# A change to a kernel

A Trainium2 kernel in raw Bass for eight cores. Each change is traced through the code before it is run; then its result is given, and at the end why.

## The inputs

From the reference program:

~~~python
kernel_name = 'mk_seq_postln_d1_jaxref_r4_c762b7'
~~~

The reference program's inputs, by name, type and shape, before any split over the cores:

~~~text
L0_attn_x: float32 [2, 2048, 256]
L0_attn_ln1_g: float32 [256]
L0_attn_ln1_b: float32 [256]
L0_attn_Wq: float32 [256, 1024]
L0_attn_Wk: float32 [256, 1024]
L0_attn_Wv: float32 [256, 1024]
L0_attn_Wo: float32 [1024, 256]
L0_attn_ln2_g: float32 [256]
L0_attn_ln2_b: float32 [256]
L0_attn_Wf1: float32 [256, 1024]
L0_attn_Wf2: float32 [1024, 256]
L0_ffn_q_w: float32 [256, 256]
L0_ffn_q_b: float32 [256]
L0_ffn_k_w: float32 [256, 128]
L0_ffn_k_b: float32 [128]
L0_ffn_v_w: float32 [256, 128]
L0_ffn_v_b: float32 [128]
L0_ffn_o_w: float32 [256, 256]
L0_ffn_o_b: float32 [256]
L0_ffn_router_w: float32 [256, 8]
L0_ffn_router_b: float32 [8]
L0_ffn_w1: float32 [8, 256, 512]
L0_ffn_b1: float32 [8, 512]
L0_ffn_w2: float32 [8, 512, 256]
L0_ffn_b2: float32 [8, 256]
~~~

## The kernel

This version passes the check below. Parts that the changes do not touch are left out, as marked.

~~~python
from contextlib import ExitStack
import concourse.bass as bass
from concourse import mybir
F32 = mybir.dt.float32
BF16 = mybir.dt.bfloat16
U32 = mybir.dt.uint32
F32R = mybir.dt.float32r
ACT = mybir.ActivationFunctionType
ALU = mybir.AluOpType
AX = mybir.AxisListType
P = 128
B, T, D = 2, 2048, 256
ST = 512
NT = ST // P
STEPS = T // ST
CORES = B * STEPS
DC = D // P
H = 16
DH = 64
PAIRS = H // 2
DF = 1024
FC = DF // P
# ... lines 23 to 29 stand in the diff
EPS_LN = 1e-5
EPS_DEN = 1e-6
def identity_matrix(eng, tile, done):
    eng.memset(tile, 0.0).then_inc(done, 1)
    eng.wait_ge(done, 1)
    eng.affine_select(out=tile, in_=tile, compare_op=ALU.not_equal, fill=1.0, base=0,
                      pattern=[[-1, P]], channel_multiplier=1).then_inc(done, 1)
class Steps:
    def __init__(self, sem):
        self.sem, self.n = sem, 0
    def mark(self, instruction):
        self.n += 1
        instruction.then_inc(self.sem, 1)
def linear_attention_stage(nc, a, scratch, x3_own):
    ctx = ExitStack()
    with ctx:
        def sb(name, shape, dt=F32):
            return ctx.enter_context(nc.sbuf_tensor(name, shape, dt))
        def bank(name):
            return ctx.enter_context(nc.psum_tensor(name, [P, 512], F32))
        def sem(name):
            return ctx.enter_context(nc.semaphore(name))
        wk, wq, wv = (sb(n, [P, 2, DC, H * DH], F32R) for n in ("wk", "wq", "wv"))
# ... lines 53 to 55 left out
        qw, kw, vw = (sb(n, [P, DC, LAT]) for n in ("qw", "kw", "vw"))
        ln1g, ln1b, ln2g, ln2b = (sb(n, [P, DC]) for n in ("ln1g", "ln1b", "ln2g", "ln2b"))
        qb, kb = sb("qb", [LAT, 1]), sb("kb", [LAT, 1])
        vb = sb("vb", [P, LAT])
        ident = sb("ident", [P, P])
# ... lines 61 to 66 left out
        feat_parts = sb("feat_parts", [P, 2, DC, ST], F32R)
# ... lines 68 to 75 left out
        ex = sb("ex", [P, 2, ST])
        feat = ex
        qT = sb("qT", [P, PAIRS, ST])
        kT = sb("kT", [P, PAIRS, ST])
        work = sb("work", [P, 8, ST])
        att = work[:, 0:4, :].rearrange("p f (h s) -> p (f h) s", s=P)
        o_rows = [work[:, 2 * half + 1, :] for half in range(2)]
        kt = work[:, 4:6, :].rearrange("p f (h d) -> p (f h) d", d=DH)
# ... lines 84 to 90 stand in the diff
        hidden_parts = sb("hidden_parts", [P, 2, 2, ST], F32R)
        vt = sb("vt", [P, H, DH + 1])
        den = sb("den", [P, 2, 2, 4])
        state = sb("state", [P, PAIRS, 2, DH + 1])
# ... lines 95 to 101 stand in the diff
        Z = A + KQ
        QUERY_BANKS = Z + Z
        def query_bank(g, n):
            return NUM[n] if g == 0 and n < 2 else QUERY_BANKS[n]
        HIDDEN_BANKS = Z
        V2 = KQ[1]
        num_den = ctx.enter_context(nc.psum_tensor("num_den", [P, 1024], F32))
        NUM = [num_den[:, 512 * o:512 * o + 512] for o in range(2)]
# ... lines 110 to 117 left out
        made = sem("made")
# ... lines 119 to 132 left out
        o_ready, o_turned, o_taken = sem("o_ready"), sem("o_turned"), sem("o_taken")
        hidden_full, hidden_ready = sem("hidden_full"), sem("hidden_ready")
        ffn_full, ffn_taken = sem("ffn_full"), sem("ffn_taken")
        v2_full, v2_taken = sem("v2_full"), sem("v2_taken")
        proj_full, proj_taken = sem("proj_full"), sem("proj_taken")
        dve = sem("dve")
        parts_ready = sem("parts_ready")
# ... lines 140 to 146 stand in the diff
        K_EARLY = 5
        block = ctx.enter_context(nc.Block())
        def by_chunk(t):
            return t.rearrange("(c p) n -> p c n", p=P)
        def staged(i):
            return kT[:, 4 * i:4 * i + 4, :].rearrange("p (c o) s -> p c (o s)", c=DC)
        xs = a["L0_attn_x"].rearrange("(n p) d -> p n d", p=P)
        @block.sync
        def _(sp):
# ... lines 156 to 159 left out
            sp.dma_start(wo[:, :, :], by_chunk(a["L0_attn_Wo"])).then_inc(w_ld, 16)
            for dst, name in ((kw, "L0_ffn_k_w"), (vw, "L0_ffn_v_w")):
                sp.dma_start(dst[:, :, :], by_chunk(a[name])).then_inc(w_ld, 16)
            q_cols = by_chunk(a["L0_ffn_q_w"]).rearrange("p c (h d) -> p c h d", h=H)
            for c in range(DC):
                sp.dma_start(qw[:, c, :].rearrange("p (h d) -> p h d", h=H), q_cols[:, c, :, 0:KPH]).then_inc(w_ld, 16)
# ... lines 166 to 187 stand in the diff
            pool.memset(minus_half[:, :], -0.5).then_inc(made, 1)
            pool.wait_ge(made, 1)
            pool.memset(ident[:, :], 0.0).then_inc(made, 1)
            pool.wait_ge(made, 2)
            pool.affine_select(out=ident[:, :], in_=ident[:, :], compare_op=ALU.not_equal, fill=1.0, base=0,
                               pattern=[[-1, P]], channel_multiplier=1).then_inc(made, 1)
# ... lines 194 to 206 left out
            def split_late(i, w, name):
                src = by_chunk(a[name])
                n = w.shape[2] // 2
                for half in range(2):
                    rows = slice(half * n, half * n + n)
                    stage = x3[:, :, :].rearrange("p t d -> p (t d)").rearrange("p (c k) -> p c k", c=n)
                    pool.dma_start(stage, src[:, rows, :]).then_inc(late_ld, 16)
                    loaded.n += 16
                    pool.wait_ge(late_ld, loaded.n)
                    for k in range(2):
                        part = (slice(None), slice(k * 512, k * 512 + 512)) if n == 1 else (slice(2 * k, 2 * k + 2), slice(None))
                        high, low = (w[:, m, rows, :][:, part[0], part[1]] for m in range(2))
                        pool.tensor_copy(high, stage[:, part[0], part[1]]).then_inc(late_split[i], 1)
                        pool.wait_ge(late_split[i], 4 * half + 2 * k + 1)
                        pool.tensor_tensor(low, stage[:, part[0], part[1]], high, ALU.subtract).then_inc(late_split[i], 1)
# ... lines 222 to 228 left out
            def body(g, first, last):
# ... lines 230 to 239 left out
                root1(1, slice(0, NT - 1), 2 * g + 1)
                root1(1, slice(NT - 1, NT), 2 * g + 2)
                add_input(g)
            root(0, 0)
            pool.memset(causal[:, :], 1.0).then_inc(made, 1)
            pool.wait_ge(made, 4)
            pool.affine_select(out=causal[:, :], in_=causal[:, :], compare_op=ALU.is_ge, fill=0.0, base=0,
                               pattern=[[1, P]], channel_multiplier=-1).then_inc(made, 1)
            pool.wait_ge(made, 5)
            for g in range(STEPS):
                body(g, g == 0, g == STEPS - 1)
            root1(2, slice(0, NT - 1), STEPS)
            root1(2, slice(NT - 1, NT), STEPS + 1)
        W_ALL = 16 * 5
        @block.vector
        def _(v):
            own = Steps(dve)
            def split_input(i, half):
                w = (wk, wq)[i]
                cols = slice(512 * half, 512 * half + 512)
                v.wait_ge(in_ld[i], 16)
                for c in range(DC):
                    v.tensor_copy(w[:, 0, c, cols], staged(i)[:, c, cols]).then_inc(in_split[i], 1)
                v.wait_ge(in_split[i], 4 * half + 2)
                for c in range(DC):
                    v.tensor_tensor(w[:, 1, c, cols], staged(i)[:, c, cols], w[:, 0, c, cols],
                                    ALU.subtract).then_inc(in_split[i], 1)
            def split_feat(g, c):
# ... lines 268 to 270 left out
                own.mark(v.tensor_copy(feat_parts[:, 0, c, :], feat[:, c, :]))
                v.wait_ge(dve, own.n)
                v.tensor_tensor(feat_parts[:, 1, c, :], feat[:, c, :], feat_parts[:, 0, c, :], ALU.subtract).then_inc(feat_split, 1)
            def statistics(k, g, src):
                for t in range(NT):
                    own.mark(v.bn_stats(stats[:, t, :], src(t)))
                v.wait_ge(dve, own.n)
                for t in range(NT):
                    own.mark(v.bn_aggr(meanvar[:, t, :], stats[:, t, :]))
                v.wait_ge(dve, own.n)
                v.tensor_scalar(var_eps[:, :], meanvar[:, :, 1], EPS_LN, None, ALU.add).then_inc(var_ready[k], 1)
            def normalise(k, g, src, dst):
                v.wait_ge(rstd_ready[k], g + 1)
                for t in range(NT):
                    v.tensor_scalar(dst[:, t, :], src(t), meanvar[:, t, 0:1], rstd[:, t:t + 1],
                                    ALU.subtract, ALU.mult).then_inc(norm_ready[k], 1)
            def statistics1(k, tiles, source, counts):
                for t in tiles:
                    v.wait_ge(source, counts(t))
                    own.mark(v.bn_stats(stats1[:, t, :], y_tile(t)))
                v.wait_ge(dve, own.n)
                for t in tiles:
                    own.mark(v.bn_aggr(meanvar1[:, t, :], stats1[:, t, :]))
                v.wait_ge(dve, own.n)
                cols = slice(tiles[0], tiles[-1] + 1)
                v.tensor_scalar(var_eps1[:, cols], meanvar1[:, cols, 1], EPS_LN, None, ALU.add).then_inc(var_ready[k], 1)
            def residual_statistics(g, tiles):
                statistics1(1, tiles, u_taken, lambda t: g * U_USES + (3 * t + 3 if t < NT - 1 else U_USES))
            def normalise1(k, tiles, done):
                v.wait_ge(rstd_ready[k], done)
                for t in tiles:
                    v.tensor_scalar(x3[:, t, :], y_tile(t), meanvar1[:, t, 0:1], rstd1[:, t:t + 1],
                                    ALU.subtract, ALU.mult).then_inc(norm_ready[k], 1)
# ... lines 304 to 306 left out
            def phi_queries(g, n):
                v.wait_ge(q_exp, g * PAIRS + n + 1)
                v.scalar_tensor_tensor(qT[:, n, :], query_bank(g, n)[:, :], 0.0, ex[:, n % 2, :], ALU.max, ALU.add).then_inc(q_phi, 1)
            def mask(g, ch, q):
# ... lines 311 to 313 left out
                v.tensor_tensor(att[:, 8 * (q // 2) + q % 2:8 * (q // 2) + 8:2, :], KQ[q % 2][:, :].rearrange("p (h s) -> p h s", h=4),
                                causal[:, :].rearrange("p (o s) -> p o s", o=1).broadcast_to([P, 4, P]), ALU.mult).then_inc(masked, 1)
            def update(g, ch, half, use):
                v.wait_ge(u_full, g * U_USES + use + 1)
                pairs = slice(4 * half, 4 * half + 4)
                for o in range(2):
                    rows = slice(o * DH, (o + 1) * DH)
                    add = v.tensor_tensor(state[rows, pairs, o, :], state[rows, pairs, o, :],
                                          U[rows, 0:4 * (DH + 1)].rearrange("p (i w) -> p i w", i=4), ALU.add)
                add.then_inc(u_taken, 1)
            def divide(g, ch, half):
# ... lines 325 to 330 left out
                own.mark(v.tensor_scalar(den[:, half, :, :], outs[:, :, :, DH], EPS_DEN, None, ALU.max))
                v.wait_ge(dve, own.n)
                own.mark(v.reciprocal(den[:, half, :, :], den[:, half, :, :]))
                v.wait_ge(dve, own.n)
                v.tensor_tensor(o_rows[half].rearrange("p (b h d) -> p b h d", b=2, h=4), outs[:, :, :, 0:DH],
                                den[:, half, :, :].rearrange("p b (h w) -> p b h w", w=1).broadcast_to([P, 2, 4, DH]),
# ... lines 337 to 342 left out
            def next_values(g):
                v.wait_ge(v2_full, g + 1)
                if g:
                    v.wait_ge(v_stored, 16 * g)
                v.tensor_tensor(vst[:, :, :], V2[:, :].rearrange("p (t n) -> p t n", t=NT),
                                vb[:, :].rearrange("p (o n) -> p o n", o=1).broadcast_to([P, NT, LAT]), ALU.add).then_inc(v2_taken, 1)
# ... lines 349 to 361 stand in the diff
                mine = own_step[:, g:g + 1]
                if g == 0:
                    v.tensor_scalar(x3_own[:, :, :], x3[:, :, :], mine, None, ALU.mult).then_inc(own_added, 1)
                else:
                    v.wait_ge(own_added, g)
                    v.scalar_tensor_tensor(x3_own[:, :, :], x3[:, :, :], mine, x3_own[:, :, :],
                                           ALU.mult, ALU.add).then_inc(own_added, 1)
            def split_feat2(g):
                for c in range(DC):
                    v.wait_ge(norm_taken[1], g * DC + c + 1)
                    own.mark(v.tensor_copy(feat2_parts[:, 0, c, :], feat2[:, c, :]))
                    v.wait_ge(dve, own.n)
                    v.tensor_tensor(feat2_parts[:, 1, c, :], feat2[:, c, :], feat2_parts[:, 0, c, :],
# ... lines 375 to 382 stand in the diff
                own.mark(v.tensor_copy(high, gelu[j % 3]))
                v.wait_ge(dve, own.n)
                v.tensor_tensor(low, gelu[j % 3], high,
                                ALU.subtract).then_inc(hidden_split, 1)
            def x_tile(t):
                return x_norm[:, t, :]
# ... lines 389 to 398 left out
            def body(g, first, last):
# ... lines 400 to 405 left out
                if first:
                    v.wait_ge(made, 5)
# ... lines 408 to 467 left out
                        if n == PAIRS - 2 and not first:
                            split_others(g - 1)
                for j in range(FC):
                    split_hidden(g, j)
                    if j == 2 and last:
                        split_first(g - 1)
# ... lines 474 to 480 stand in the diff
            normalise(0, 0, x_tile, xn)
            split_input(0, 0)
            for c in range(DC):
                split_feat(0, c)
            split_input(0, 1)
            for n in range(PAIRS):
# ... lines 487 to 505 left out
        def _(s):
# ... lines 507 to 509 left out
            s.dma_start(qb[:, :], a["L0_ffn_q_b"].rearrange("(h e d) -> h e d", h=H, e=2)[:, 0, :]
# ... lines 511 to 513 left out
            s.dma_start(vb[:, :], a["L0_ffn_v_b"].rearrange("(o n) -> o n", o=1).broadcast_to([P, LAT])).then_inc(small_ld, 16)
# ... lines 515 to 532 left out
            def take_projection(g, bias):
# ... lines 534 to 536 left out
                s.activation(proj[:, g // STEPS, :], A[g // STEPS][:, :], ACT.Identity, bias=bias[:, :]).then_inc(proj_taken, 1)
# ... lines 538 to 599 left out
        def _(pe):
            def turn(blocks, full, into=TR):
                for i, block_in in enumerate(blocks):
                    last = pe.transpose(into[:, i * P:(i + 1) * P], block_in, ident[:, :])
# ... lines 604 to 619 left out
            def pair_projection(w, n, into, full):
                split_project(into[:, :], lambda i, c: w[:, i, c, n * P:(n + 1) * P],
# ... lines 622 to 662 left out
            def scores(g, ch, half):
# ... lines 664 to 667 left out
                for i in range(4):
                    pair = 4 * half + i
                    for o in range(2):
                        rows = slice(o * DH, (o + 1) * DH)
                        last = pe.matmul(KQ[o][:, i * P:(i + 1) * P], kT[rows, pair, ch * P:(ch + 1) * P],
                                         qT[rows, pair, ch * P:(ch + 1) * P], start=True, stop=True)
# ... lines 674 to 688 left out
            def output_pair(g, ch, half, i):
# ... lines 690 to 700 left out
                into = NUM[i // 2][:, (i % 2) * 2 * (DH + 1):(i % 2 + 1) * 2 * (DH + 1)]
                pe.matmul(into, qT[:, pair, ch * P:(ch + 1) * P], state[:, pair, :, :].rearrange("p o w -> p (o w)"),
                          start=True, stop=False)
                for o in range(2):
                    last = pe.matmul(into[:, o * (DH + 1):(o + 1) * (DH + 1)], att[:, 2 * pair + o, :], vt[:, 2 * pair + o, :],
# ... lines 706 to 730 left out
            def next_values(g):
                pe.wait_ge(norm_taken[2], g * DC + DC)
                for t in range(NT):
                    for c in range(DC):
                        last = pe.matmul(V2[:, t * LAT:(t + 1) * LAT], feat3[:, c, t * P:(t + 1) * P], vw[:, c, :],
# ... lines 736 to 744 left out
            def body(g, first, last):
# ... lines 746 to 817 left out
                def hidden_out(j):
# ... lines 819 to 823 left out
                    for t in range(NT):
                        for k, (h, w) in enumerate(((0, 0), (0, 1), (1, 0))):
                            last_mm = pe.matmul(FFN[t], hidden_parts[:, j % 2, h, t * P:(t + 1) * P], wf2[:, w, j, :],
# ... lines 827 to 840 left out
            pe.wait_ge(made, 3)
# ... lines 842 to 851 left out
            for c in range(DC):
                turn_norm(2, STEPS - 1, c, x3)
            pe.wait_ge(own_added, STEPS)
            for c in range(DC):
                turn_norm(3, 0, c, x3_own)
            next_keys(STEPS - 1, STEPS * 8)
# ... lines 858 to 878 stand in the diff
    sums = max(h - 3, 0) + (1 if h >= 3 and u >= SUMMED_AFTER else 0)
    return h * UNITS + u + turns + sums
def turn_slot(h):
    return raw_slot(h + 1, TURNED_AFTER) - 1 if h < H - 1 else raw_slot(H - 1, UNITS - 1) + 1
def sum_slot(h):
    return raw_slot(h + 3, SUMMED_AFTER) - 1 if h < H - 3 else turn_slot(H - 1) + 1 + h - (H - 3)
class ExpertConstants:
    def __init__(self, nc, ctx):
        def sb(name, shape, dt=F32):
            return ctx.enter_context(nc.sbuf_tensor(name, shape, dt))
# ... lines 889 to 891 left out
        self.ident = sb("c_ident", [P, P])
        self.iota_i, self.iota = sb("iota_i", [P, E], mybir.dt.int32), sb("iota", [P, E])
        self.minus_half = sb("c_minus_half", [P, 1])
        self.ao = sb("ao", [LAT, ST])
        self.ld = ctx.enter_context(nc.semaphore("c_ld"))
        self.made = ctx.enter_context(nc.semaphore("c_made"))
        self.LD = 16 * (5 + NT)
def load_expert_constants(sp, a, ec):
    sp.dma_start(ec.ow[:, :], a["L0_ffn_o_w"][0:LAT, :]).then_inc(ec.ld, 16)
    sp.dma_start(ec.rw[:, :, :], a["L0_ffn_router_w"].rearrange("(c p) e -> p c e", p=P)).then_inc(ec.ld, 16)
    sp.dma_start(ec.b2[:, :], a["L0_ffn_b2"]).then_inc(ec.ld, 16)
    sp.dma_start(ec.ob[:, :], a["L0_ffn_o_b"].rearrange("(c p) -> p c", p=P),
                 allow_slow_non_contiguous=True).then_inc(ec.ld, 16)
    sp.dma_start(ec.b1[:, :, :], a["L0_ffn_b1"].rearrange("e (j p) -> p e j", p=P),
                 allow_slow_non_contiguous=True).then_inc(ec.ld, 16)
    for t in range(NT):
        sp.dma_start(ec.rb[:, t, :], a["L0_ffn_router_b"].rearrange("(o n) -> o n", o=1).broadcast_to([P, E])).then_inc(ec.ld, 16)
def make_expert_constants(pool, ec):
    pool.iota(ec.iota_i[:, :], pattern=[[1, E]], base=0, channel_multiplier=0).then_inc(ec.made, 1)
    pool.wait_ge(ec.made, 3)
    pool.tensor_copy(ec.iota[:, :], ec.iota_i[:, :]).then_inc(ec.made, 1)
    pool.memset(ec.minus_half[:, :], -0.5).then_inc(ec.made, 1)
    pool.wait_ge(ec.made, 5)
    pool.wait_ge(ec.ld, ec.LD)
def softmax_attention_stage(nc, a, scratch, w1, w2, ec):
    ctx = ExitStack()
    with ctx:
        def sb(name, shape, dt=F32):
            return ctx.enter_context(nc.sbuf_tensor(name, shape, dt))
        def ps(name, shape, dt=F32):
# ... lines 922 to 936 stand in the diff
        ao_rows = w_in[:, (E - 2) % 2, 0, :].rearrange("p (t h d) -> p t h d", t=NT, h=H)
        shares = sb("shares", [P, H, NT, 1])
        S1 = [ps(f"raw{i}", [P, 1024]) for i in range(2)]
# ... lines 940 to 945 stand in the diff
        w_split = sem("w_split")
# ... lines 947 to 976 stand in the diff
                elif e == 1:
                    sp.wait_ge(v_set, 2)
                sp.dma_start(w_in[:, e % 2, 0:2, :], a["L0_ffn_w1"][e].rearrange("(c p) n -> p c n", p=P)).then_inc(w_ld[e % 2], 16)
                sp.dma_start(w_in[:, e % 2, 2:4, :].rearrange("p i (j d) -> p (i j) d", d=D),
                             a["L0_ffn_w2"][e].rearrange("(j p) d -> p j d", p=P)).then_inc(w_ld[e % 2], 16)
            load_stack(0)
            sp.dma_start(v_in, scratch["v"]).then_inc(v_ld, 16)
            for h in range(1, SETS):
                load_stack(h)
            load_weights(0)
            load_expert_constants(sp, a, ec)
            load_weights(1)
            for h in range(H):
                load_shift(h)
                if h + SETS - 1 < H and h:
                    load_stack(h + SETS - 1)
                if h >= 2 and h % 2 == 0 and h // 2 + 1 < E:
# ... lines 994 to 999 stand in the diff
            pool.affine_select(out=ec.ident[:, :], in_=ec.ident[:, :], compare_op=ALU.not_equal, fill=1.0, base=0,
                               pattern=[[-1, P]], channel_multiplier=1).then_inc(ec.made, 1)
            pool.wait_ge(v_set, 1)
            pool.wait_ge(v_ld, 16)
            pool.tensor_copy(v_all[:, :, :, 0:KPH].rearrange("p c h d -> p (c h) d"),
                             v_in.rearrange("p c (h d) -> p (c h) d", d=KPH)).then_inc(v_set, 1)
            pool.memset(pick[:, :], 0.0).then_inc(picked, 1)
            for q in range(PARTIALS):
                pool.wait_ge(picked, q + 1)
                pool.affine_select(out=pick[:, :], in_=pick[:, :], compare_op=ALU.not_equal, fill=1.0, base=-q * VM,
                                   pattern=[[-1, VW]], channel_multiplier=1).then_inc(picked, 1)
            def split_weights(n):
                e, u = divmod(n, FOUR)
                if u == 0:
                    pool.wait_ge(w_ld[e % 2], 32 * (e // 2 + 1))
                w = w1[:, e, u, :, :] if u < 2 else w2[:, e, u - 2, :, :]
                pool.tensor_copy(w[:, 0, :], w_in[:, e % 2, u, :]).then_inc(w_split, 1)
# ... lines 1017 to 1029 stand in the diff
                upto = min(E * FOUR, (h + 1) * E * FOUR // (H - 1))
                for n in range(done, upto):
                    split_weights(n)
                done = upto
# ... lines 1034 to 1039 stand in the diff
                n = raw_slot(h, u)
                v.wait_ge(slot_full, n + 1)
                v.tensor_reduce(tops[:, h % 2, half, tile:tile + 1], S1[n % 2][:, :], axis=AX.X, op=ALU.max).then_inc(slot_taken, 1)
# ... lines 1043 to 1052 stand in the diff
                v.tensor_copy(sums[:, h, :, :], S1[n % 2][:, 0:NT * VW].rearrange("p (t w) -> p t w", t=NT)).then_inc(slot_taken, 1)
            def weigh_outputs(heads, count, done):
                v.wait_ge(slot_taken, sum_slot(heads.stop - 1) + 1)
                v.reciprocal(shares[:, heads, :, :], sums[:, heads, :, KPH:VW]).then_inc(shares_ready, 1)
                v.wait_ge(shares_ready, done)
                v.tensor_tensor(ao_rows[:, :, heads, :].rearrange("p t h d -> p h t d"), sums[:, heads, :, 0:KPH],
                                shares[:, heads, :, :].broadcast_to([P, count, NT, KPH]), ALU.mult).then_inc(ao_ready, 1)
            for h in range(H):
                for u in range(UNITS):
                    if h and u == TURNED_AFTER:
                        take_rows(h - 1)
# ... lines 1064 to 1069 stand in the diff
            v.wait_ge(w_split, (E - 1) * UNIT_SPLITS)
            weigh_outputs(slice(0, H - 1), H - 1, 1)
            take_sums(H - 1)
            weigh_outputs(slice(H - 1, H), 1, 2)
            v.wait_ge(ao_turned, 1)
            v.tensor_copy(ec.ao[:, :], AO_TURNED[:, :]).then_inc(av_clear, 1)
            v.wait_ge(av_clear, 2)
        @block.scalar
        def _(s):
            def take_output(h):
                s.wait_ge(av_quad, (h + 1) * QUADS)
                if h >= 2:
                    s.wait_ge(slot_full, sum_slot(h - 2) + 1)
                s.activation(av_out[:, h % 2, :], AV[:, :], ACT.Copy).then_inc(av_taken, 1)
            for r in range(H * KEY_TILES):
                s.wait_ge(shifted_full, r + 1)
                if r >= PT:
                    s.wait_ge(av_quad, (r - PT) // PARTIALS + 1)
                s.activation(pt[:, r % PT, :], S2[r % SHIFT_BANKS][:, :], ACT.Exp, scale=KPH ** -0.5).then_inc(exp_done, 1)
                if r % KEY_TILES == 2 and r >= KEY_TILES:
                    take_output(r // KEY_TILES - 1)
            take_output(H - 1)
        @block.tensor
        def _(pe):
            def free_slot(n):
                if n >= 2:
                    pe.wait_ge(slot_taken, n - 1)
                return S1[n % 2]
            def raw(h, u):
                tile, half = divmod(u, 2)
                if u == 0:
# ... lines 1101 to 1119 stand in the diff
                if h == 0:
                    pe.wait_ge(picked, PARTIALS + 1)
                for t in range(NT):
                    last = pe.matmul(into[:, t * VW:(t + 1) * VW], av_out[:, h % 2, t * P:(t + 1) * P], pick[:, :],
                                     start=True, stop=True)
                last.then_inc(slot_full, 1)
            def ahead(i):
                h, u = divmod(i, UNITS)
                if h < H:
                    raw(h, u)
                if 1 <= h <= H and u == TURNED_AFTER - 1:
                    turn_tops(h - 1)
                if 3 <= h <= H + 1 and u == SUMMED_AFTER - 1:
                    sum_parts(h - 3)
            def shifted(r):
# ... lines 1135 to 1147 stand in the diff
                if k == 0:
                    pe.wait_ge(av_clear, 1)
                    pe.wait_ge(v_set, 2)
                if quad == 0 and h:
                    pe.wait_ge(av_taken, h)
# ... lines 1153 to 1161 stand in the diff
            shifted(1)
            for k in range(H * QUADS):
                at = k * PARTIALS
                shifted(at + 2)
                ahead(LEAD + 2 * k)
                shifted(at + 3)
                if k:
                    weigh(k - 1)
                shifted(at + 4)
                ahead(LEAD + 2 * k + 1)
                shifted(at + 5)
# ... lines 1173 to 1178 stand in the diff
def experts_stage(nc, scratch, ec, x3, w1, w2, out):
    ctx = ExitStack()
    with ctx:
        def sb(name, shape, dt=F32):
            return ctx.enter_context(nc.sbuf_tensor(name, shape, dt))
        def bank(name):
            return ctx.enter_context(nc.psum_tensor(name, [P, 512], F32))
        def sem(name):
            return ctx.enter_context(nc.semaphore(name))
        ow, rw, ob, b1, rb, b2 = ec.ow, ec.rw, ec.ob, ec.b1, ec.rb, ec.b2
        ident, iota, minus_half = ec.ident, ec.iota, ec.minus_half
        aoT = ec.ao
        moe, res = sb("moe", [P, NT, D]), sb("res", [P, NT, D])
        mlaT = sb("mlaT", [P, DC, ST])
        mla_parts = sb("mla_parts", [P, 2, DC, ST], F32R)
# ... lines 1194 to 1203 left out
        combT = sb("combT", [E, ST])
        gelu = sb("gelu", [P, 2, ST])
        h1 = sb("h1", [P, 2, 2, EC, ST], F32R)
# ... lines 1207 to 1240 left out
        def _(v):
            own = Steps(dve)
            def step(instruction):
                own.mark(instruction)
                v.wait_ge(dve, own.n)
            def by_expert(column):
                return column.rearrange("p (t o) -> p t o", o=1).broadcast_to([P, NT, E])
            def split(high, low, src, done):
                step(v.tensor_copy(high, src))
                v.tensor_tensor(low, src, high, ALU.subtract).then_inc(done, 1)
# ... lines 1251 to 1259 left out
            def route():
                v.wait_ge(logits_full, 1)
                step(v.tensor_tensor(logits[:, :, :], R[:, 0:NT * E].rearrange("p (t e) -> p t e", t=NT), rb[:, :, :], ALU.add))
                step(v.tensor_reduce(small[:, :], logits[:, :, :], axis=AX.X, op=ALU.max))
                v.tensor_tensor(logits[:, :, :], logits[:, :, :], by_expert(small[:, :]), ALU.subtract).then_inc(logits_ready, 1)
                v.wait_ge(exp_ready, 1)
                step(v.tensor_reduce(small[:, :], probs[:, :, :], axis=AX.X, op=ALU.add))
                step(v.reciprocal(small[:, :], small[:, :]))
                own.mark(v.tensor_tensor(probs[:, :, :], probs[:, :, :], by_expert(small[:, :]), ALU.mult))
                v.wait_ge(dve, own.n)
                for t in range(NT):
                    own.mark(v.max(best[:, t, :], probs[:, t, :]))
                v.wait_ge(dve, own.n)
                for t in range(NT):
                    own.mark(v.max_index(best_at[:, t, :], best[:, t, :], probs[:, t, :]))
                step(v.tensor_tensor(weight_sum[:, :], best[:, :, 0], best[:, :, 1], ALU.add))
                step(v.tensor_scalar(weight_sum[:, :], weight_sum[:, :], 1e-8, None, ALU.add))
                own.mark(v.tensor_copy(at_f[:, :, :], best_at[:, :, 0:2]))
                step(v.reciprocal(weight_sum[:, :], weight_sum[:, :]))
                for k in range(2):
                    own.mark(v.tensor_tensor(weight[:, :, k], best[:, :, k], weight_sum[:, :], ALU.mult))
                v.wait_ge(dve, own.n)
                for t in range(NT):
                    for k in range(2):
                        own.mark(v.tensor_scalar(chosen[:, k, t, :], iota[:, :], at_f[:, t, k:k + 1], weight[:, t, k:k + 1],
                                                 ALU.is_equal, ALU.mult))
                v.wait_ge(dve, own.n)
# ... lines 1287 to 1314 left out
            def normalise(t):
                v.wait_ge(rstd_ready, t + 1)
                v.tensor_scalar(res[:, t, :], res[:, t, :], meanvar[:, t, 0:1], rstd[:, t:t + 1],
                                ALU.subtract, ALU.mult).then_inc(res_ready, 1)
# ... lines 1319 to 1353 left out
        def _(pe):
# ... lines 1355 to 1376 left out
            def turn_weights():
                pe.wait_ge(comb_ready, 1)
                for t in range(NT):
                    last = pe.transpose(CT[0:E, t * P:(t + 1) * P], comb[:, t, :], ident[:, :])
# ... lines 1381 to 1399 left out
                hidden(e)
                expert_out(e - 1)
                if e == BIAS_AT - 1:
                    turn_weights()
                if e == BIAS_AT:
                    second_biases()
# ... lines 1406 to 1414 stand in the diff
        with (
            nc.sbuf_tensor("w1", [P, E, DC, 2, EF], F32R) as w1,
            nc.sbuf_tensor("w2", [P, E, 2, 2, EF], F32R) as w2,
            ExitStack() as small,
        ):
            ec = ExpertConstants(nc, small)
            softmax_attention_stage(nc, a, scratch, w1, w2, ec)
            experts_stage(nc, scratch, ec, x3_own, w1, w2, out)
# ... lines 1423 to 1425 left out
def kernel(**inputs):
# ... lines 1427 to 1431 left out
    aps = {name: nc.dram_tensor(f"in_{name}", weights[f"in_{name}"].shape, F32, kind="ExternalInput").ap()
           for name in _WEIGHTS}
    aps["L0_attn_x"] = nc.dram_tensor("in_x", [T, D], F32, kind="ExternalInput").ap()
    aps["own_step"] = nc.dram_tensor("in_own_step", [P, STEPS], F32, kind="ExternalInput").ap()
    out = nc.dram_tensor("out", [ST, D], F32, kind="ExternalOutput").ap()
# ... lines 1437 to 1439 left out
    for core in range(CORES):
        batch, step = divmod(core, STEPS)
# ... lines 1442 to 1445 left out
    return np.concatenate([r.results[core]["out"] for core in range(CORES)]).reshape(B, T, D)
~~~

## The check

Each version is built for the chip and then run in the instruction-level simulator with its race detector on. The run must end, and the outputs must be finite and agree with the reference within bounds. A version can fail by a data race, a semaphore race, a deadlock, NaN or inf, wrong values, a read of memory that it has not written, or a refusal by the build. The simulator fills memory that was never written with NaN and refuses most reads of bytes that still belong to an earlier tile.

## Change 1, to the kernel above

~~~diff
--- before.py
+++ after.py
@@ -23,7 +23,7 @@
 LAT = D // 2
 KPH = LAT // H
 VW = KPH + 1
-PARTS = 2
+PARTS = 3
 E = 8
 EF = 2 * D
 EC = EF // P
@@ -84,7 +84,7 @@
         oT = work[:, 6:8, :].rearrange("p f (h s) -> p (f h) s", s=P)
         gelu = [work[:, i, :] for i in (0, 1, 3)]
         vst = work[:, 2, :].rearrange("p (t n) -> p t n", t=NT)
-        proj = work[:, 4:7:2, :]
+        proj, rest = work[:, 4:7:2, :], work[:, 5:8:2, :]
         feat2 = work[:, 6:8, :]
         feat3 = x_norm[:, :, :].rearrange("p t d -> p (t d)").rearrange("p (c s) -> p c s", c=DC)
         feat2_parts = sb("feat2_parts", [P, 2, DC, ST], F32R)
@@ -95,7 +95,7 @@
         x1 = sb("x1", [P, NT, D])
         y = x1
         x3 = sb("x3", [P, NT, D])
-        parts = [sb("parts", [P, PARTS, ST], F32R)[:, :, :], qT[:, 0:PARTS, :].bitcast(F32R)]
+        parts = [sb("parts", [P, PARTS, ST], BF16)[:, :, :], qT[:, 0:PARTS, 0:ST // 2].bitcast(BF16)]
         A = [bank("acc0"), bank("acc1")]
         TR = bank("turn")
         KQ = [bank("kq0"), bank("kq1")]
@@ -140,7 +140,6 @@
         own_added = sem("own_added")
         skip_ready = sem("skip_ready")
         parts_stored, v_stored = sem("parts_stored"), sem("v_stored")
-        ones_made, ones_stored = sem("ones_made"), sem("ones_stored")
         U_USES = 3 * NT
         FFN = [bank[:, 0:D] for bank in (NUM[0], NUM[1], U, TR)]
         SMALL = 16 * 8
@@ -166,22 +165,17 @@
             def store_values(g):
                 sp.wait_ge(v2_taken, g + 1)
                 sp.dma_start(scratch["v"][:, g * NT:(g + 1) * NT, :], vst[:, :, :]).then_inc(v_stored, 16)
-            sp.wait_ge(ones_made, 1)
-            minus_ones = hidden_parts[:, :, :, :].rearrange("p a b s -> p (a b s)").bitcast(F32)
-            sp.dma_start(scratch["k"][:, STACKED, :, :], minus_ones).then_inc(ones_stored, 16)
-            sp.dma_start(scratch["q"][:, STACKED, :, :], minus_ones[:, 0:ST]).then_inc(ones_stored, 16)
             for g in range(STEPS + 1):
                 if g < STEPS - 1:
                     store_values(g)
                 sp.wait_ge(parts_ready, g + 1)
-                for j in range(STACKED):
-                    if g < STEPS:
-                        sp.dma_start(scratch["k"][:, j, :, g * ST:(g + 1) * ST], parts[0][:, K_ROWS[j], :].bitcast(F32)).then_inc(parts_stored, 16)
-                    else:
-                        sp.dma_start(scratch["q"][:, j, :, :], parts[1][:, Q_ROWS[j], :].bitcast(F32)).then_inc(parts_stored, 16)
+                if g < STEPS:
+                    for i in range(PARTS):
+                        sp.dma_start(scratch["k"][:, i, :, g * ST:(g + 1) * ST], parts[0][:, i, :]).then_inc(parts_stored, 16)
+                else:
+                    sp.dma_start(scratch["q"], parts[1]).then_inc(parts_stored, 16)
             store_values(STEPS - 1)
-            sp.wait_ge(ones_stored, 16 * 2)
-            sp.wait_ge(parts_stored, 16 * STACKED * (STEPS + 1))
+            sp.wait_ge(parts_stored, 16 * (PARTS * STEPS + 1))
             sp.wait_ge(v_stored, 16 * STEPS)
         @block.gpsimd
         def _(pool):
@@ -349,13 +343,17 @@
             def split_first(g):
                 v.wait_ge(proj_taken, g + 1)
                 if 0 < g < STEPS:
-                    v.wait_ge(parts_stored, 16 * STACKED * g)
+                    v.wait_ge(parts_stored, 16 * PARTS * g)
                 place = g // STEPS
                 own.mark(v.tensor_copy(parts[place][:, 0, :], proj[:, place, :]))
+                v.wait_ge(dve, own.n)
+                own.mark(v.tensor_tensor(rest[:, place, :], proj[:, place, :], parts[place][:, 0, :], ALU.subtract))
             def split_others(g):
                 place = g // STEPS
                 v.wait_ge(dve, own.n)
-                v.tensor_tensor(parts[place][:, 1, :], proj[:, place, :], parts[place][:, 0, :],
+                own.mark(v.tensor_copy(parts[place][:, 1, :], rest[:, place, :]))
+                v.wait_ge(dve, own.n)
+                v.tensor_tensor(parts[place][:, 2, :], rest[:, place, :], parts[place][:, 1, :],
                                 ALU.subtract).then_inc(parts_ready, 1)
             def keep_own(g):
                 v.wait_ge(norm_ready[2], g * NT + NT)
@@ -375,8 +373,6 @@
                                     ALU.subtract).then_inc(feat2_split, 1)
             def split_hidden(g, j):
                 v.wait_ge(hidden_ready, g * FC + j + 1)
-                if g == 0 and j == 0:
-                    v.wait_ge(ones_stored, 16 * 2)
                 if j >= 2:
                     v.wait_ge(hidden_used, g * (FC - 1) + j - 1)
                 high, low = (hidden_parts[:, j % 2, i, :] for i in range(2))
@@ -474,7 +470,6 @@
                     if j == 3 and last:
                         split_others(g - 1)
             v.memset(vt[:, :, DH:DH + 1], 1.0).then_inc(set_up, 1)
-            v.memset(hidden_parts[:, :, :, :].bitcast(F32), -1.0).then_inc(ones_made, 1)
             v.memset(state[:, :, :, :], 0.0).then_inc(set_up, 1)
             v.wait_ge(x_first_ld, 16)
             statistics(0, 0, x_tile)
@@ -858,21 +853,19 @@
             own_queries()
             next_values(STEPS - 1)
 KEY_TILES = T // P
-RG = 32
-GROUPS = P // RG
 UNITS = 2 * NT
 VM = 32
 PARTIALS = P // VM
 QUADS = KEY_TILES // PARTIALS
 SETS = 4
 FOUR = 4
-PT = 10
+PT = 8
 SHIFT_BANKS = 3
-K_ROWS, Q_ROWS = (0, 1, 0), (0, 0, 1)
-STACKED = len(K_ROWS)
-RAW_ROWS = STACKED * KPH
+STACK = PARTS * PARTS * KPH
+ROWS = 96
+TWO_MINUS_ONES = -(1 + 0xBF80 / 2 ** 23)
 LEAD = UNITS + 6
-TURNED_AFTER = 2
+TURNED_AFTER = 4
 SUMMED_AFTER = 6
 def raw_slot(h, u):
     turns = max(h - 1, 0) + (1 if h and u >= TURNED_AFTER else 0)
@@ -922,15 +915,18 @@
             return ctx.enter_context(nc.psum_tensor(name, shape, dt))
         def sem(name):
             return ctx.enter_context(nc.semaphore(name))
-        qs = sb("qs", [P, SETS, ST], F32R)
-        ks = sb("ks", [P, SETS, ST], F32R)
+        qs = sb("qs", [P, SETS, ST], BF16)
+        ks = sb("ks", [P, SETS, T], BF16)
         v_all = sb("v_all", [P, KEY_TILES, H, VW])
         w_in = sb("w_in", [P, 2, FOUR, 512])
         v_in = w_in[:, 1, :, :].rearrange("p i (c n) -> p (i c) n", n=LAT)
         pt = sb("pt", [P, PT, ST])
         tops = sb("tops", [P, 2, 2, NT])
-        top = sb("top", [NT, 2, P])
-        top_rows = sb("top_rows", [NT, 2, 2, P], F32R)
+        top = sb("top", [P, 2, NT])
+        rest = sb("rest", [P, NT])
+        top_parts = sb("top_parts", [P, PARTS, NT], BF16)
+        top_rows = sb("top_rows", [PARTS * NT, 2, P], BF16)
+        identb = sb("identb", [P, P], BF16)
         av_out = sb("av_out", [P, 2, ST])
         pick = sb("pick", [P, VW])
         sums = sb("sums", [P, H, NT, VW])
@@ -940,6 +936,8 @@
         S2 = [ps(f"shifted{i}", [P, 512]) for i in range(SHIFT_BANKS)]
         AV = ps("av", [P, 512])
         AO_TURNED = S2[0]
+        def turned_rows(n):
+            return S1[n % 2][0:PARTS * NT, 0:P // 2].bitcast(BF16)
         stack_ld = [sem(f"stack_ld{h}") for h in range(H)]
         shift_ld = [sem(f"shift_ld{i}") for i in range(2)]
         w_ld = [sem(f"b_w_ld{i}") for i in range(2)]
@@ -947,30 +945,31 @@
         picked, av_clear = sem("picked"), sem("av_clear")
         v_ld, v_set = sem("v_ld"), sem("v_set")
         slot_full, slot_taken = sem("slot_full"), sem("slot_taken")
-        rows_high, rows_ready = sem("rows_high"), sem("rows_ready")
+        tops_max, tops_split, tops_ready = sem("tops_max"), sem("tops_split"), sem("tops_ready")
+        k_minus, q_clear, b_made = sem("k_minus"), sem("q_clear"), sem("b_made")
         shifted_full, exp_done = sem("shifted_full"), sem("exp_done")
         av_quad, av_taken = sem("av_quad"), sem("av_taken")
         shares_ready, ao_ready, ao_turned = sem("shares_ready"), sem("ao_ready"), sem("ao_turned")
         block = ctx.enter_context(nc.Block())
         STACK_LD = 16 * 2
-        SHIFT_LD = 16 * 2 * GROUPS
         UNIT_SPLITS = 2 * FOUR
         @block.sync
         def _(sp):
             def load_stack(h):
                 if h >= SETS:
                     sp.wait_ge(shifted_full, (h - SETS + 1) * KEY_TILES)
-                sp.dma_start(qs[:, h % SETS, :].bitcast(F32), scratch["q"][h].rearrange("j d s -> (j d) s")
-                             .rearrange("(o r) s -> o r s", o=1).broadcast_to([GROUPS, RG, ST])).then_inc(stack_ld[h], 16)
-                sp.dma_start(ks[:, h % SETS, :].bitcast(F32), scratch["k"][h].rearrange("j d (g s) -> g (j d) s", g=GROUPS))\
-                  .then_inc(stack_ld[h], 16)
+                else:
+                    sp.wait_ge(q_clear, 2)
+                sp.dma_start(qs[0:STACK, h % SETS, :], scratch["q"][h * KPH:(h + 1) * KPH, :, :].rearrange("d j s -> (d j) s")
+                             .rearrange("(o r) s -> o r s", o=1).broadcast_to([PARTS, PARTS * KPH, ST])).then_inc(stack_ld[h], 16)
+                if 0 < h < SETS:
+                    sp.wait_ge(k_minus, h)
+                sp.dma_start(ks[0:STACK, h % SETS, :], scratch["k"][h].rearrange("i d t -> (i d) t")
+                             .rearrange("r (o t) -> r o t", o=1).broadcast_to([PARTS * KPH, PARTS, T])).then_inc(stack_ld[h], 16)
             def load_shift(h):
-                sp.wait_ge(rows_ready, h + 1)
-                for g in range(GROUPS):
-                    for i in range(2):
-                        row = g * RG + RAW_ROWS + i
-                        sp.dma_start(qs[row:row + 1, h % SETS, :].rearrange("o (t s) -> o t s", s=P).bitcast(F32),
-                                     top_rows[:, h % 2, i, :].bitcast(F32)).then_inc(shift_ld[h % 2], 16)
+                sp.wait_ge(slot_taken, turn_slot(h) + 1)
+                sp.dma_start(qs[STACK:STACK + PARTS, h % SETS, :].rearrange("r (t s) -> r t s", s=P),
+                             top_rows[:, h % 2, :]).then_inc(shift_ld[h % 2], 16)
             def load_weights(e):
                 if e >= 2:
                     sp.wait_ge(w_split, (e - 1) * UNIT_SPLITS)
@@ -994,6 +993,13 @@
                     load_weights(h // 2 + 1)
         @block.gpsimd
         def _(pool):
+            for i in range(1, SETS):
+                pool.memset(ks[64:ROWS, i, :].bitcast(F32), TWO_MINUS_ONES).then_inc(k_minus, 1)
+            pool.wait_ge(k_minus, SETS - 1)
+            pool.memset(identb[:, :], 0.0).then_inc(b_made, 1)
+            pool.wait_ge(b_made, 1)
+            pool.affine_select(out=identb[:, :], in_=identb[:, :], compare_op=ALU.not_equal, fill=1.0, base=0,
+                               pattern=[[-1, P]], channel_multiplier=1).then_inc(b_made, 1)
             pool.memset(v_all[:, :, :, :], 1.0).then_inc(v_set, 1)
             pool.memset(ec.ident[:, :], 0.0).then_inc(ec.made, 1)
             pool.wait_ge(ec.made, 1)
@@ -1017,13 +1023,16 @@
                 pool.wait_ge(w_split, n * 2 + 1)
                 pool.tensor_tensor(w[:, 1, :], w_in[:, e % 2, u, :], w[:, 0, :], ALU.subtract).then_inc(w_split, 1)
             def split_tops(h):
-                pool.wait_ge(slot_taken, turn_slot(h) + 1)
-                if h >= 2:
-                    pool.wait_ge(shift_ld[h % 2], h // 2 * SHIFT_LD)
-                high, low = (top_rows[:, h % 2, i, :] for i in range(2))
-                pool.tensor_copy(high, top[:, h % 2, :]).then_inc(rows_high, 1)
-                pool.wait_ge(rows_high, h + 1)
-                pool.tensor_tensor(low, top[:, h % 2, :], high, ALU.subtract).then_inc(rows_ready, 1)
+                pool.wait_ge(tops_max, h + 1)
+                if h:
+                    pool.wait_ge(slot_full, turn_slot(h - 1) + 1)
+                pool.tensor_copy(top_parts[:, 0, :], top[:, h % 2, :]).then_inc(tops_split, 1)
+                pool.wait_ge(tops_split, 3 * h + 1)
+                pool.tensor_tensor(rest[:, :], top[:, h % 2, :], top_parts[:, 0, :], ALU.subtract).then_inc(tops_split, 1)
+                pool.wait_ge(tops_split, 3 * h + 2)
+                pool.tensor_copy(top_parts[:, 1, :], rest[:, :]).then_inc(tops_split, 1)
+                pool.wait_ge(tops_split, 3 * h + 3)
+                pool.tensor_tensor(top_parts[:, 2, :], rest[:, :], top_parts[:, 1, :], ALU.subtract).then_inc(tops_ready, 1)
             done = 0
             for h in range(H):
                 split_tops(h)
@@ -1034,6 +1043,8 @@
             make_expert_constants(pool, ec)
         @block.vector
         def _(v):
+            v.memset(ks[64:ROWS, 0, :].bitcast(F32), TWO_MINUS_ONES).then_inc(q_clear, 1)
+            v.memset(qs[64:ROWS, :, :].bitcast(F32), 0.0).then_inc(q_clear, 1)
             v.memset(AV[:, :], 0.0).then_inc(av_clear, 1)
             def maxima(h, u):
                 tile, half = divmod(u, 2)
@@ -1043,10 +1054,14 @@
             def take_rows(h):
                 n = turn_slot(h)
                 if h >= 2:
-                    v.wait_ge(rows_ready, h - 1)
+                    v.wait_ge(shift_ld[h % 2], h // 2 * 16)
                 v.wait_ge(slot_full, n + 1)
-                v.tensor_reduce(top[:, h % 2, :], S1[n % 2][0:NT, 0:2 * P].rearrange("t (f s) -> t s f", f=2),
-                                axis=AX.X, op=ALU.max).then_inc(slot_taken, 1)
+                v.tensor_copy(top_rows[:, h % 2, :], turned_rows(n)).then_inc(slot_taken, 1)
+            def larger_tops(h):
+                v.wait_ge(slot_taken, raw_slot(h, UNITS - 1) + 1)
+                if h >= 2:
+                    v.wait_ge(tops_ready, h - 1)
+                v.tensor_tensor(top[:, h % 2, :], tops[:, h % 2, 0, :], tops[:, h % 2, 1, :], ALU.max).then_inc(tops_max, 1)
             def take_sums(h):
                 n = sum_slot(h)
                 v.wait_ge(slot_full, n + 1)
@@ -1064,6 +1079,7 @@
                     if h >= 3 and u == SUMMED_AFTER:
                         take_sums(h - 3)
                     maxima(h, u)
+                larger_tops(h)
             take_rows(H - 1)
             take_sums(H - 3)
             take_sums(H - 2)
@@ -1101,19 +1117,14 @@
                     pe.wait_ge(stack_ld[h], STACK_LD)
                 into = free_slot(raw_slot(h, u))
                 for part in range(2):
-                    g = 2 * half + part
-                    rows = slice(g * RG, g * RG + RAW_ROWS)
-                    last = pe.matmul(into[:, part * 512:(part + 1) * 512], qs[rows, h % SETS, tile * P:(tile + 1) * P],
-                                     ks[rows, h % SETS, :], start=True, stop=True)
+                    cols = slice((2 * half + part) * 512, (2 * half + part + 1) * 512)
+                    last = pe.matmul(into[:, part * 512:(part + 1) * 512], qs[0:ROWS, h % SETS, tile * P:(tile + 1) * P],
+                                     ks[0:ROWS, h % SETS, cols], start=True, stop=True)
                 last.then_inc(slot_full, 1)
             def turn_tops(h):
-                pe.wait_ge(slot_taken, raw_slot(h, UNITS - 1) + 1)
-                into = free_slot(turn_slot(h))
-                if h == 0:
-                    pe.wait_ge(ec.made, 2)
-                for half in range(2):
-                    last = pe.transpose(into[0:NT, half * P:(half + 1) * P], tops[:, h % 2, half, :], ec.ident[:, :])
-                last.then_inc(slot_full, 1)
+                pe.wait_ge(tops_ready, h + 1)
+                free_slot(turn_slot(h))
+                pe.transpose(turned_rows(turn_slot(h)), top_parts[:, :, :].rearrange("p i t -> p (i t)"), identb[:, :]).then_inc(slot_full, 1)
             def sum_parts(h):
                 pe.wait_ge(av_taken, h + 1)
                 into = free_slot(sum_slot(h))
@@ -1135,13 +1146,11 @@
                 if r >= H * KEY_TILES:
                     return
                 h, c = divmod(r, KEY_TILES)
-                i, g = divmod(c, GROUPS)
                 if c == 0:
-                    pe.wait_ge(shift_ld[h % 2], (h // 2 + 1) * SHIFT_LD)
+                    pe.wait_ge(shift_ld[h % 2], (h // 2 + 1) * 16)
                 if r >= SHIFT_BANKS:
                     pe.wait_ge(exp_done, r - SHIFT_BANKS + 1)
-                rows = slice(g * RG, g * RG + RAW_ROWS + 2)
-                pe.matmul(S2[r % SHIFT_BANKS][:, :], ks[rows, h % SETS, i * P:(i + 1) * P], qs[rows, h % SETS, :],
+                pe.matmul(S2[r % SHIFT_BANKS][:, :], ks[0:ROWS, h % SETS, c * P:(c + 1) * P], qs[0:ROWS, h % SETS, :],
                           start=True, stop=True).then_inc(shifted_full, 1)
             def weigh(k):
                 h, quad = divmod(k, QUADS)
@@ -1153,9 +1162,10 @@
                 for q in range(PARTIALS):
                     r = k * PARTIALS + q
                     pe.wait_ge(exp_done, r + 1)
-                    last = pe.matmul(AV[q * VM:q * VM + VW, :], v_all[:, q * (T // GROUPS // P) + quad, h, :],
+                    last = pe.matmul(AV[q * VM:q * VM + VW, :], v_all[:, quad * PARTIALS + q, h, :],
                                      pt[:, r % PT, :], start=(quad == 0), stop=(quad == QUADS - 1))
                 last.then_inc(av_quad, 1)
+            pe.wait_ge(b_made, 2)
             for i in range(LEAD):
                 ahead(i)
             shifted(0)
@@ -1173,6 +1183,7 @@
             weigh(H * QUADS - 1)
             sum_parts(H - 1)
             pe.wait_ge(ao_ready, 2)
+            pe.wait_ge(ec.made, 2)
             for t in range(NT):
                 last = pe.transpose(AO_TURNED[:, t * P:(t + 1) * P], ao_rows[:, t, :, :].rearrange("p h d -> p (h d)"), ec.ident[:, :])
             last.then_inc(ao_turned, 1)
@@ -1406,9 +1417,9 @@
             expert_out(E - 1)
 def post_ln_block(nc, a, out):
     scratch = {
-        "k": nc.dram_tensor("k_parts", [H, STACKED + 1, KPH, T], F32).ap(),
+        "k": nc.dram_tensor("k_parts", [H, PARTS, KPH, T], BF16).ap(),
         "v": nc.dram_tensor("v_scratch", [P, T // P, LAT], F32).ap(),
-        "q": nc.dram_tensor("q_parts", [H, STACKED + 1, KPH, ST], F32).ap(),
+        "q": nc.dram_tensor("q_parts", [LAT, PARTS, ST], BF16).ap(),
     }
     with nc.sbuf_tensor("x3_own", [P, NT, D], F32) as x3_own:
         linear_attention_stage(nc, a, scratch, x3_own)
~~~

### Trace

1. Hunks in order.
- `PARTS` becomes 3.
- `rest = work[:, 5:8:2, :]` is a new view. `parts` becomes BF16, with place 1 over `qT[:, 0:3, 0:256]`.
- `ones_made` and `ones_stored` go, with the -1 memset of `hidden_parts`.
- The stores to `scratch["k"]` and `scratch["q"]` and the `parts_stored` counts change.
- `split_first` and `split_others` make three parts.
- Constants: `PT` 8, `STACK`, `ROWS` 96, `TURNED_AFTER` 4.
- Stage two: `qs` and `ks` are BF16, `ks` holds T keys, and `top`, `rest`, `top_parts`, `top_rows`, `identb` and `turned_rows` are new or reshaped.
- New semaphores are `tops_max`, `tops_split`, `tops_ready`, `k_minus`, `q_clear` and `b_made`.
- Loads, memsets, Pool splitting, `take_rows`, `larger_tops`, `raw`, `turn_tops`, `shifted`, the `weigh` index, two PE waits and the scratch shapes change.

2. Removed waits. `ones_made` was awaited by sync, and `ones_stored` by sync and `split_hidden`. All three waits are removed with their increments, and no printed line still names them.

3. Stage-one splitting. `split_first` copies `proj` to part 0, waits on `dve`, and subtracts into `rest`. `split_others` waits, copies part 1, waits, and subtracts into part 2, raising `parts_ready`. Each read after write has its wait. Inputs start at partition 0, so no quadrant differs.

4. Does `rest` destroy live data? Place 0 is work slot 5, the second half of `kt`; place 1 is slot 7, the second half of `feat2`. `proj` already takes slots 4 and 6 of the same buffers over the same span, and `v.wait_ge(proj_taken, g + 1)` precedes the write. PE matmuls complete in order, so earlier reads of `kt` are over once the projection is full. `gelu` uses 0, 1, 3 and `vst` uses 2. The lines that place `split_first` in a middle body and refill `kt` are left out, so a small residue stays.

5. Store counts. For g=0..3 there are three DMAs, 48 each, and one of 16 for q: the final wait is 16*(3*4+1)=208, exact. `split_first` at g=1 waits 48 and at g=3 waits 144, all that has been issued. At g=4 the target is in `qT`, after the last attention.

6. Do the stacks pair correctly? q source rows are d*3+j, repeated three times: row = o*24+d*3+j. k rows are (i*8+d)*3+o = i*24+d*3+o. Row 24a+3d+b therefore multiplies q part b with k part a at the same d: nine products, 72 rows. q scratch is `[LAT, PARTS, ST]`, and head h takes rows 8h..8h+7.

7. The constant. 1+0xBF80/2^23 is 0x3F80BF80; negated it is 0xBF80BF80, two bf16 values of -1. The memsets cover partitions 64..95. For `ks` set 0 and all of `qs`, `load_stack` waits `q_clear` 2; sets 1..3 wait `k_minus` h. The DMA then overwrites 64..71. Rows 72..95 of `ks` stay -1, and rows 75..95 of `qs` stay 0. Every row of the 96 is written before `raw` waits on `stack_ld[h]`.

8. `raw` now reads `qs[0:ROWS]`, including shift rows 72..74. For h=0..3 they are zero. For h=4 they hold head 0's shift, since `load_stack` writes only 0..71. Raw scores become qk - c0, and the new top is c4 = m4 - c0. Is the output then wrong? The shifted scores become qk - m4 + c0, a constant per query. `weigh_outputs` divides by the sum in column KPH of the same exponentials, so the constant cancels. The exponent's peak is c(h-4) times 0.354; heads 8 and 12 alternate m8-m4+m0 and so on, with no geometric growth. fp32 overflow would need a shift near 250, unlikely after layer normalisation. Odd, but harmless.

9. Order on those rows. `load_shift(h)` waits `slot_taken` of `turn_slot(h)`, after all eight raw units of h were taken. The shifted reads of h-4 are over by `shifted_full` in `load_stack(h)`. PE waited for `shift_ld` of h-4 before `raw(h)`. No race appears.

10. Slots. `turn_slot(0)` = `raw_slot(1,4)`-1 = 8+4+1-1 = 12. PE turns at h=1,u=3, after slots 0..11; vector takes rows before u=4. The last turn is at h=16,u=3, i=131, and the last ahead index is 14+127=141, which is `sum_parts(14)` at h=17,u=5. The numbering agrees.

11. Pool chain. `tops_split` reaches 3h+1, 3h+2, 3h+3, each awaited, then `tops_ready`. Reuse of `top_parts` waits `slot_full` of the previous turn. `top[h%2]` reuse waits `tops_ready` h-1. `top_rows` reuse waits `shift_ld[h%2]` at 16*(h//2), exactly the earlier loads of that parity.

12. The transpose: `[128,12]` bf16 to `[12,128]` bf16 in one bank. The Trainium skill's PSUM page says a 2-byte transpose writes aligned pairs; unit step, an even 128 and start 0 keep each element in place. VectorE reads PSUM, and GpSimd touches only SBUF. Row i*4+t maps to `qs` row 72+i, tile t.

13. Cycles? `shifted(16)` falls at k=3, after `ahead(20)`; `turn_tops(1)` is i=19, earlier. On Pool, h=7 reaches n=16, expert 4, loaded after `load_shift(6)` and `load_stack(9)`, which needs `shifted_full` 96. PE needs `tops_ready` 9 only at k=30, when 96 is long passed. At h=13, n=28 needs 192, while turn 14 is k=54, about r=218. No cycle.

14. `PT`=8. Exp r waits quad (r-8)//4+1. `shifted(4k+4)` needs exp 4k+1, hence quad k-1, which is `weigh(k-2)`, issued an iteration before. `shifted(4k+7)` needs exp 4k+4, hence `weigh(k-1)`, issued in iteration k. Progress holds.

15. Keys now run c in order, and `v_all` index `quad * PARTIALS + q` equals c. `identb` is guarded by `pe.wait_ge(b_made, 2)`, and `ec.ident` by `ec.made` 2 before its sole printed use here. Space: `ks` +8192, `qs` -4096, `pt` -4096, with smaller `top` and `top_rows`, so stage two shrinks; `parts` shrinks too.

16. Weighing. No certain fault was found. The riskiest new access is `raw` reading stale shift rows, closed by the division through `shares`; next is `rest` over `kt`, with its placement partly hidden. The forecast is a pass.

Verdict before the run: it passes the check (chance of passing: 80 in 100).

### Result

The version passed the check. It also gave the right result on a Trainium2 chip.

## Why change 1 passed

A near version failed with a data race:

~~~text
RaceCondition: Serialization hazard (Pool instruction with Q7 core 0 writing SBUF partitions 64-79 then Pool instruction with Q7 core 4 writing SBUF partitions 64-79): the earlier instruction is Pool instruction #71 and engine Pool is only synchronized with Pool instructions through #68 when the current instruction issues; two Q7 cores both reading, or both writing, the same 16 SBUF partitions at the same time can corrupt data and hang the Pool engine (seen on trn2 hardware). Make the Pool engine wait for the earlier instruction's completion before it issues the current one.
Earlier instruction:
[cut]
~~~

From that version to this one:

~~~diff
--- before.py
+++ after.py
@@ -960,9 +960,9 @@
                     sp.wait_ge(shifted_full, (h - SETS + 1) * KEY_TILES)
                 else:
-                    sp.wait_ge(q_clear, 1)
+                    sp.wait_ge(q_clear, 2)
                 sp.dma_start(qs[0:STACK, h % SETS, :], scratch["q"][h * KPH:(h + 1) * KPH, :, :].rearrange("d j s -> (d j) s")
                              .rearrange("(o r) s -> o r s", o=1).broadcast_to([PARTS, PARTS * KPH, ST])).then_inc(stack_ld[h], 16)
-                if h < SETS:
-                    sp.wait_ge(k_minus, h + 1)
+                if 0 < h < SETS:
+                    sp.wait_ge(k_minus, h)
                 sp.dma_start(ks[0:STACK, h % SETS, :], scratch["k"][h].rearrange("i d t -> (i d) t")
                              .rearrange("r (o t) -> r o t", o=1).broadcast_to([PARTS * KPH, PARTS, T])).then_inc(stack_ld[h], 16)
@@ -996,4 +996,5 @@
             for i in range(1, SETS):
                 pool.memset(ks[64:ROWS, i, :].bitcast(F32), TWO_MINUS_ONES).then_inc(k_minus, 1)
+            pool.wait_ge(k_minus, SETS - 1)
             pool.memset(identb[:, :], 0.0).then_inc(b_made, 1)
             pool.wait_ge(b_made, 1)
@@ -1043,5 +1044,5 @@
         @block.vector
         def _(v):
-            v.memset(ks[64:ROWS, 0, :].bitcast(F32), TWO_MINUS_ONES).then_inc(k_minus, 1)
+            v.memset(ks[64:ROWS, 0, :].bitcast(F32), TWO_MINUS_ONES).then_inc(q_clear, 1)
             v.memset(qs[64:ROWS, :, :].bitcast(F32), 0.0).then_inc(q_clear, 1)
             v.memset(AV[:, :], 0.0).then_inc(av_clear, 1)
~~~

The easiest place to break is the start of stage two on Pool. `pool.memset(ks[64:ROWS, i, :].bitcast(F32), TWO_MINUS_ONES)` starts at partition 64, so Q7 core 0 writes 64-79. `pool.memset(identb[:, :], 0.0)` starts at partition 0, so core 4 writes 64-79. The two tiles do not overlap. The rule comes from the message: two cores must not both write the same 16 partitions at once, and issue order on Pool does not prevent it.

`pool.wait_ge(k_minus, SETS - 1)` orders them. The near version lacks it. Its message has instruction #71 writing with core 0 while Pool is synchronised only through #68, then core 4 on the same partitions. Likely #71 is the third `ks` memset and the later one the `identb` memset.

The count 3 is sound only because the vector memset of `ks` set 0 now raises `q_clear`. In the near version it also raised `k_minus`, so 3 could have been met with a Pool memset still open. The sync waits follow: `q_clear` 2 covers both vector memsets, and `k_minus` h covers Pool's memset of set h. Later printed Pool writes in stage two start at partition 0, so each core keeps its partitions.

The trace in hindsight. The forecast was right, but no step looked at the hazard that the near version met. Step 7 came closest: it paired sets 1..3 with `k_minus` h and set 0 with `q_clear` 2. It gave the partitions of the memsets as 64..95, but did not ask which Q7 cores write them, and it did not take up `pool.wait_ge(k_minus, SETS - 1)`. Step 11 followed only the later Pool chain. Step 16 ranked the stale shift rows as riskiest.

The recount agrees on 208, turn slot 12, ahead index 141, and the waits 96 and 192.

Step 4 rested on left-out lines for the placement of `rest` over `kt`. The run settles that, and for the check's inputs it settles the stale shift rows of step 8. Larger score ranges were not run.

To carry over. Where a change adds a Pool instruction that starts at a partition other than 0, compare which Q7 core touches each 16 partitions in the neighbouring Pool instructions, even on different tiles. Check that the count of a wait between them could not have been met with the earlier Pool instruction still open.
